# A change to a kernel

A Trainium2 kernel in raw Bass for eight cores. Each change is traced through the code before it is run; then its result is given, and at the end why.

## The inputs

From the reference program:

~~~python
kernel_name = 'mk_seq_preln_d1_jaxref_2048_65b3bd'
def setup_inputs(seed: int = 0):
    np.random.seed(seed)
    _w = jnp.asarray
    def _L0_attn_setup():
        import jax, jax.numpy as jnp
        import numpy as np
        BATCH, SEQ, D_MODEL, D_STATE = (4, 4096, 2048, 1024)
        key = jax.random.key(seed)
        kx, kb, kc = jax.random.split(key, 3)
        x = jax.random.normal(kx, (BATCH, SEQ, D_MODEL), dtype=jnp.float32)
        B = jax.random.normal(kb, (D_STATE, D_MODEL), dtype=jnp.float32) * 0.01
        C = jax.random.normal(kc, (D_MODEL, D_STATE), dtype=jnp.float32) * 0.01
        D = jnp.zeros((D_MODEL,), dtype=jnp.float32)
        return {'x': x, 'B': B, 'C': C, 'D': D}
    _L0_attn_in = _L0_attn_setup()
    def _L0_ffn_setup():
        import jax, jax.numpy as jnp
        import numpy as np
        DIM = 2048
        HID = 5632
        ZERO_POINT = 128.0
        def _qlinear(x, wq, scale):
            W = (wq.astype(jnp.float32) - ZERO_POINT) * scale[:, None]
            return jnp.einsum('bsd,hd->bsh', x, W)
        key = jax.random.key(seed)
        ks = jax.random.split(key, 7)
        B, S = (4, 2048)
        sg = jax.random.uniform(ks[1], (HID,)) * (0.02 / np.sqrt(DIM)) + 0.0001
        su = jax.random.uniform(ks[3], (HID,)) * (0.02 / np.sqrt(DIM)) + 0.0001
        sd = jax.random.uniform(ks[5], (DIM,)) * (0.02 / np.sqrt(HID)) + 0.0001
        return {'x': jax.random.normal(ks[0], (B, S, DIM), dtype=jnp.float32), 'wq_gate': jax.random.randint(ks[2], (HID, DIM), 0, 256, dtype=jnp.int32), 's_gate': sg, 'wq_up': jax.random.randint(ks[4], (HID, DIM), 0, 256, dtype=jnp.int32), 's_up': su, 'wq_down': jax.random.randint(ks[6], (DIM, HID), 0, 256, dtype=jnp.int32), 's_down': sd}
    _L0_ffn_in = _L0_ffn_setup()
    _d = {
        "L0_attn_x": _L0_attn_in["x"],
        "L0_attn_B": _L0_attn_in["B"],
        "L0_attn_C": _L0_attn_in["C"],
        "L0_attn_D": _L0_attn_in["D"],
        "L0_ffn_wq_gate": _L0_ffn_in["wq_gate"],
        "L0_ffn_s_gate": _L0_ffn_in["s_gate"],
        "L0_ffn_wq_up": _L0_ffn_in["wq_up"],
        "L0_ffn_s_up": _L0_ffn_in["s_up"],
        "L0_ffn_wq_down": _L0_ffn_in["wq_down"],
        "L0_ffn_s_down": _L0_ffn_in["s_down"],
    }
    _x0 = _d["L0_attn_x"]
    _d["L0_attn_x"] = jax.random.normal(jax.random.fold_in(jax.random.key(seed), 1), (16, 2048, 2048), dtype=_x0.dtype)
    del _x0
    return _d
~~~

## The kernel

This version passes the check below. Parts that the changes do not touch are left out, as marked.

~~~python
import numpy as np
import concourse.bass as bass
import concourse.mybir as mybir
from concourse.bass_utils import run_bass_kernel_spmd
from contextlib import ExitStack
F32 = mybir.dt.float32
BF16 = mybir.dt.bfloat16
FP16 = mybir.dt.float16
I32 = mybir.dt.int32
AF = mybir.ActivationFunctionType
ALU = mybir.AluOpType
NCORE = 8
TOK = 4096
D = 2048
NST = 1024
HID = 5632
DC = D // 128
NCH = NST // 128
HC = HID // 128
SL = 4
NBLK = TOK // 512
NT = TOK // 128
PT = 1024
NPASS = TOK // PT
GT = PT // 128
NSET = HC
# ... lines 27 to 33 stand in the diff
class Lane:
    def __init__(self, sem):
        self.sem = sem
        self.n = 0
class Stream:
    def __init__(self, sem):
        self.sem = sem
# ... lines 41 to 43 left out
    def wait(self, *tokens):
        for t in tokens:
            if t is None:
                continue
            if isinstance(t, list):
                self.wait(*t)
                continue
            sem, value = t
            if self.passed.get(sem.name, 0) >= value:
                continue
            self.passed[sem.name] = value
            self.ops.append(lambda e, s=sem, v=value: e.wait_ge(s, v))
    def do(self, fn, *tokens, mark=True):
        self.wait(*tokens)
        if not mark:
            self.ops.append(fn)
            return None
        self.n += 1
        self.ops.append(lambda e, f=fn: f(e).then_inc(self.sem, 1))
        return (self.sem, self.n)
    def dma(self, lane, fn, *tokens):
        self.wait(*tokens)
        lane.n += 16
        self.ops.append(lambda e, f=fn: f(e).then_inc(lane.sem, 16))
        return (lane.sem, lane.n)
# ... lines 69 to 71 left out
def build_nc():
    nc = bass.Bass("TRN2", target_bir_lowering=False)
    xin = nc.dram_tensor("xin", [TOK, D], F32, kind="ExternalInput").ap()
    wgi = nc.dram_tensor("wgi", [HC, 128, D], I32, kind="ExternalInput").ap()
    wui = nc.dram_tensor("wui", [HC, 128, D], I32, kind="ExternalInput").ap()
    wdi = nc.dram_tensor("wdi", [SL * 11, 128, D], I32, kind="ExternalInput").ap()
    bmi = nc.dram_tensor("bmi", [NCH, 128, D], F32, kind="ExternalInput").ap()
    cmi = nc.dram_tensor("cmi", [SL, 2, 128, D], F32, kind="ExternalInput").ap()
    sgc = nc.dram_tensor("sgc", [128, HC], F32, kind="ExternalInput").ap()
    suc = nc.dram_tensor("suc", [128, HC], F32, kind="ExternalInput").ap()
    sdb = nc.dram_tensor("sdb", [SL, 128, 512], F32, kind="ExternalInput").ap()
    dbc = nc.dram_tensor("dbc", [128, D], F32, kind="ExternalInput").ap()
    ident = nc.dram_tensor("ident", [128, 128], FP16, kind="ExternalInput").ap()
# ... lines 85 to 90 stand in the diff
        E = ctx.enter_context
        SGC = E(nc.sbuf_tensor("SGC", [128, HC], F32))
        SUC = E(nc.sbuf_tensor("SUC", [128, HC], F32))
        IDENT = E(nc.sbuf_tensor("IDENT", [128, 128], FP16))
        NEGH = E(nc.sbuf_tensor("NEGH", [128, 1], F32))
# ... lines 96 to 100 left out
        BNS = E(nc.sbuf_tensor("BNS", [128, 6, 4, 6], F32))
        BNA = E(nc.sbuf_tensor("BNA", [128, 6, 2], F32))
        with ExitStack() as actx:
            A = actx.enter_context
# ... lines 105 to 114 left out
            HFM1 = A(nc.sbuf_tensor("HFM1", [128, DC, 512], FP16))
            TDV = A(nc.sbuf_tensor("TDV", [128, 512], F32))
        with ExitStack() as sctx:
            BST = [sctx.enter_context(nc.sbuf_tensor(f"BSTP{i}", [128, 8 * 1024], F32))
                   for i in range(1)]
# ... lines 120 to 145 stand in the diff
            return Lane(E(nc.semaphore(name)))
        SP = Stream(E(nc.semaphore("SP_DONE")))
        ACT = Stream(E(nc.semaphore("ACT_DONE")))
        DVE = Stream(E(nc.semaphore("DVE_DONE")))
        POOL = Stream(E(nc.semaphore("POOL_DONE")))
        PE = Stream(E(nc.semaphore("PE_DONE")))
# ... lines 152 to 158 left out
        L_LQ = [lane(f"L_LQ{i}") for i in range(NLQ)]
        L_RING = [lane(f"L_RING{i}") for i in range(NRING)]
        L_IMG = [lane(f"L_IMG{i}") for i in range(NRING)]
        L_SET = [lane(f"L_SET{i}") for i in range(2)]
# ... lines 163 to 169 stand in the diff
        x1_stored = {}
        h2_stored = {}
        ln2_applied = {}
        tp_done = [None] * 4
        ln1_applied = {}
        ln1_rstd = {}
        dterm_done = {}
        b_cast = {}
        c_cast = {}
        mm_b_last = {}
# ... lines 180 to 189 left out
        def combine(col, j, *tokens):
            tok = DVE.do(lambda e: e.bn_aggr(BNA[:, j, :], BNS[:, j, :, :]), *tokens)
# ... lines 192 to 196 left out
        def rsqrt(col, *tokens):
            tok = POOL.do(lambda e: e.tensor_tensor(
# ... lines 199 to 201 left out
        def ln1_stats(gi):
            for c in range(4):
                tok = piece(gi % 2, c, gi % NX, x_loaded[gi])
# ... lines 205 to 218 left out
        def transpose_pe(gi):
            t = gi % 4
            for q in range(4):
                PE.wait(ln1_applied[gi], ident_loaded, bank_free[q])
# ... lines 223 to 240 left out
        def dterm_steps(quarters):
            mul_tok = {}
            def mul(i):
                gi, c = quarters[i]
                q = slice(c * 512, (c + 1) * 512)
                mul_tok[i] = POOL.do(lambda e: e.tensor_tensor(
                    TD[i % 2][:], HTM[gi % 4][:, q], DBC[:, q], ALU.mult),
                    ln1_applied[gi], dbc_loaded, td[i % 2])
            def add(i):
                gi, c = quarters[i]
                q = slice(c * 512, (c + 1) * 512)
                td[i % 2] = POOL.do(lambda e: e.tensor_tensor(
                    XT[gi % NX][:, q], XT[gi % NX][:, q], TD[i % 2][:], ALU.add), mul_tok[i])
                dterm_done[gi, c] = td[i % 2]
            def step(i):
                if i == 0:
                    mul(0)
                if i + 1 < len(quarters):
                    mul(i + 1)
                add(i)
            return [lambda i=i: step(i) for i in range(len(quarters))]
        tdv = [None]
        def dterm_dve(gi, c):
            q = slice(c * 512, (c + 1) * 512)
            tok = DVE.do(lambda e: e.tensor_tensor(
                TDV[:], HTM[gi % 4][:, q], DBC[:, q], ALU.mult), ln1_applied[gi], dbc_loaded, tdv[0])
            tdv[0] = DVE.do(lambda e: e.tensor_tensor(
                XT[gi % NX][:, q], XT[gi % NX][:, q], TDV[:], ALU.add), tok)
            dterm_done[gi, c] = tdv[0]
# ... lines 270 to 274 left out
        def mm_b(b, n):
            tok = None
            PE.wait(bank_free[n % 4], b_cast.get(n))
            if b < 2:
                PE.wait(*[hfm1_ready[4 * b + t, q] for t in range(4) for q in range(4)])
            else:
                PE.wait(*tp_done)
# ... lines 282 to 287 left out
        def mm_c(b, g, s, m, tanhs):
            bank = 4 + m % 4
            PE.wait(bank_free[bank])
            for n in range(NCH):
                PE.wait(tanhs[n], c_cast.get((s, n // 4)))
# ... lines 293 to 333 left out
        lq_user = [None] * NLQ
        lq_loaded = {}
        buf_free = {0: [], 1: [], "t": [], "g0": [], "g1": []}
        set_img = {}
        tile_img = {}
        prod = {}
        add_tok = {}
        slot_tok = {}
        ring_done = {}
        ring_img = {}
# ... lines 344 to 350 stand in the diff
                src = (wui if n % 2 else wgi)[2 * (n // 2) + k // 2, :, (k % 2) * 1024:(k % 2 + 1) * 1024]
            else:
                t, k = (i - 4 * NSET) // 2, i % 2
                src = wdi[t, :, k * 1024:(k + 1) * 1024]
            bf = lq_buf(i)
            lq_loaded[i] = (queue or SP).dma(
                L_LQ[bf], lambda e: e.dma_start(out=LQ[bf][:], in_=src), lq_user[bf],
                *buf_free["lq", max(bf, 2)])
# ... lines 359 to 363 left out
        def set_piece(n, k, engine):
            bf, i = n % 2, 4 * n + k
            before = {0: [3, "d2"], 1: [7], 2: [6], 3: [4, "d1"]}[k]
            tokens = [lq_loaded[i], set_img.get(n - 2), buf_free[bf]] + [
                prod.get((n - 2, x)) or add_tok.get((n - 2, x)) for x in before]
            dst, src = SETW[bf][:, k, :], LQ[lq_buf(i)][:]
# ... lines 370 to 377 left out
        def set_load(p, n):
            q, bf = NSET * p + n, n % 2
            tok = SP.dma(
                L_SET[bf], lambda e: e.dma_start(out=SETW[bf][:, 0:4, :], in_=gu_img[n]),
                set_img[n], prod.get((q - 2, 6)) if n >= 2 else None, *buf_free[bf])
            for k in range(4):
                slot_tok[q, k] = tok
        def set_add(p, n):
            q, bf = NSET * p + n, n % 2
            w = SETW[bf]
            def add(name, o, a, b, op, *tokens):
                add_tok[q, name] = DVE.do(lambda e: e.tensor_tensor(
                    w[:, o, :], w[:, a, :], w[:, b, :], op), *tokens)
                return add_tok[q, name]
# ... lines 392 to 401 left out
            else:
                w5 = add("w5", 5, 0, 3, ALU.add, s0, old[1], *buf_free[bf])
                add("w4", 4, 5, 1, ALU.add, w5, old[0])
                add("w6", 6, 5, 2, ALU.add, old[2])
                add_tok[q, "d1"] = add_tok[q, "d2"] = s0
# ... lines 407 to 418 stand in the diff
        def hs_add(p, step, *free):
            o, a, b, op = ((6, 1, 3, ALU.add), (1, 1, 0, ALU.subtract), (4, 0, 3, ALU.add),
                           (5, 0, 2, ALU.add), (2, 2, 3, ALU.subtract))[step]
            before = {1: [hs_ready.get((p, 6))], 2: [hs_ready.get((p, 5))]}.get(o, [])
# ... lines 423 to 429 stand in the diff
        mm_dn = {}
        def run_set(p, n):
# ... lines 432 to 438 stand in the diff
            def product(x):
                wa, hb = OPERANDS[x]
                b = BANK_OF[x]
                fresh = x in (5, 4, 1)
                if fresh:
                    PE.wait(bank_free[base + b])
                else:
                    PE.wait(*read[b])
                PE.wait(add_tok[q, NEED[x]] if x in NEED else slot_tok[q, wa])
                PE.wait(hs_ready.get((p, hb)), *hs_tile)
                for c in range(8):
                    tok = PE.do(lambda e, c=c: e.matmul(
                        bk[b], SETW[n % 2][:, wa, c * 128:(c + 1) * 128], HS[:, hb, c, :],
                        start=(fresh and c == 0), stop=(c == 7),
                        skip_group_check=not fresh), mark=(c == 7))
                prod[q, x] = tok
            def tt(out, in0, in1, op, *tokens):
                return DVE.do(lambda e: e.tensor_tensor(out[:], in0, in1[:], op), *tokens)
            def leave(hc, half, src, *tokens):
                col = h1 if half else h0
# ... lines 459 to 465 stand in the diff
                    ALU.mult, ALU.mult), *tokens, silu_tok[hc, half], su_loaded)
# ... lines 467 to 473 stand in the diff
                set_piece(n + 1, 1, ACT)
            product(4)
# ... lines 476 to 482 stand in the diff
            c12 = leave(i0, 1, bk[0], prod[q, 3])
            read[0] = [c12]
            if n + 1 < NSET:
                set_add(p, n + 1)
            product(2)
            v = tt(T1, T1[:], bk[1], ALU.subtract, prod[q, 2], u)
            c21 = leave(i1, 0, bk[1], prod[q, 2], v)
            bank_free[base + 1] = [v, c21]
# ... lines 491 to 501 stand in the diff
            if k >= NDT:
                return
            r = ring_of(k)
            free = [ring_done.get(r)] + buf_free[r // 3]
            if p == 0:
                i = 4 * NSET + 2 * k
                for h in range(2):
                    bf = lq_buf(i + h)
                    tok = DVE.do(lambda e, h=h, bf=bf: e.tensor_scalar(
# ... lines 511 to 517 left out
            else:
                tok = SP.dma(
                    L_RING[r], lambda e: e.dma_start(out=RING[r][:], in_=d_img[k]),
                    tile_img[k], *free)
            w_ready[k] = tok
        w_ready = {}
# ... lines 524 to 546 stand in the diff
        def load_b(n):
            b_loaded[n] = SP.dma(stage_lane[n], lambda e: e.dma_start(out=stage[n][:], in_=bmi[n]))
        def cast_b(n):
            b_cast[n] = DVE.do(lambda e: e.tensor_copy(
                WB[:, n, :, :], stage[n][:].rearrange("p (c m) -> p c m", c=DC)), b_loaded[n])
# ... lines 552 to 578 left out
        for step in dterm_steps([(t, c) for c in range(4) for t in range(4)]):
# ... lines 580 to 586 left out
        sg_loaded = (L_CON[1].sem, 16)
        su_loaded = (L_CON[2].sem, 16)
        dsteps = []
# ... lines 590 to 593 left out
        for b in range(NBLK):
            nb = b + 1
            more = nb < NBLK
            nxt = [4 * nb + t for t in range(4)]
            ahead = [4 * (b + 2) + t for t in range(4) if b + 2 < NBLK]
            tanhs = [None] * NCH
            if more and b > 0:
                if b == 1:
                    for g in range(4):
                        ln2_stats(0, g)
                for t in range(4 if b > 1 else 2):
                    ln1_stats(nxt[t])
            for n in range(NCH):
# ... lines 607 to 612 stand in the diff
                        dterm(4 if n < 6 else 0)
                elif b == 1:
                    if n in (1, 2, 4, 5):
                        ln2_apply(0, n - 1 - n // 4)
                        if n < 3:
# ... lines 618 to 629 left out
            if b == 0:
# ... lines 631 to 634 left out
                load_x(4, SP)
                load_x(5, SP)
            elif more:
                for t in range(1 if b == 1 else 3, 4):
# ... lines 639 to 651 stand in the diff
                    [(g, s) for g in range(4) for s in range(SL)]
            for m, (g, s) in enumerate(order):
                if b == 0 and g == 0 and s in (1, 2):
                    cast_c(2 * s + 2)
                    cast_c(2 * s + 3)
                    for i in (2 * s + 2, 2 * s + 3):
                        SP.wait(c_cast[s + 1, i % 2])
                        load_x(i + 2, SP)
                mm = mm_c(b, g, s, m, tanhs)
# ... lines 661 to 665 left out
                if 0 < b < NBLK - 1 and s == 2 and g > 0:
                    ln2_apply(b, g - 1)
                if s == SL - 1:
                    store_x1(b, g, ev)
# ... lines 670 to 686 stand in the diff
                if not more and m == 10:
                    set_add(0, 0)
            if b == 0:
                for t in range(5):
# ... lines 691 to 694 left out
                for g in range(4):
                    tile_ev[g] = evac_c(b, g, SL - 1, 12 + g, late_mm[g])
                    store_x1(b, g, tile_ev[g])
                dsteps += dterm_steps([(gi, c) for gi in nxt[:3] for c in range(4)])
                dterm(4)
# ... lines 700 to 708 stand in the diff
                    if p == 0:
                        set_piece(n + 1, 2, POOL)
                        set_piece(n + 1, 3, POOL)
                    else:
                        set_load(p, n + 1)
                run_set(p, n)
                if p == 0 and n < 8:
                    if n % 2 == 0:
# ... lines 717 to 744 stand in the diff
                    PE.wait(w_ready[k])
                    for x in range(4):
                        hc = 4 * j + x
                        PE.wait(gmul_tok[hc, g // 4])
                        tok = PE.do(lambda e, g=g, x=x, hc=hc, k=k: e.matmul(
                            PS[:, g, :], g_view(hc, slice(g * 128, (g + 1) * 128)),
# ... lines 751 to 798 stand in the diff
        @block.scalar
        def _(scalar):
            ACT.run(scalar)
        @block.vector
        def _(vector):
            DVE.run(vector)
        @block.gpsimd
        def _(gpsimd):
            POOL.run(gpsimd)
        @block.tensor
        def _(tensor):
            PE.run(tensor)
        return nc
def kernel(L0_attn_x, L0_attn_B, L0_attn_C, L0_attn_D,
# ... lines 813 to 815 left out
    B = np.ascontiguousarray(np.asarray(L0_attn_B, dtype=np.float32))
# ... lines 817 to 826 left out
    sdb = np.ascontiguousarray(np.broadcast_to(sd.reshape(SL, 1, 512), (SL, 128, 512)))
# ... lines 828 to 845 left out
    outs = [res.results[i]["out"] for i in range(NCORE)]
    return np.concatenate(outs, axis=0).reshape(16, 2048, 2048).astype(np.float32)
~~~

## The check

Each version is built for the chip and then run in the instruction-level simulator with its race detector on. The run must end, and the outputs must be finite and agree with the reference within bounds. A version can fail by a data race, a semaphore race, a deadlock, NaN or inf, wrong values, a read of memory that it has not written, or a refusal by the build. The simulator fills memory that was never written with NaN and refuses most reads of bytes that still belong to an earlier tile.

## Change 1, to the kernel above

~~~diff
--- before.py
+++ after.py
@@ -27,7 +27,8 @@
 NDT = SL * 11
 NX = 10
 NRING = 6
-NLQ = 5
+NLQ = 4
+NXS = 6
 NX1 = 8
 NTMP = 2
 EPS = 1e-5
@@ -85,6 +86,7 @@
     out = nc.dram_tensor("out", [TOK, D], F32, kind="ExternalOutput").ap()
     gu_img = nc.dram_tensor("gu_img", [NSET, 128, 4, 1024], FP16, kind="Internal").ap()
     d_img = nc.dram_tensor("d_img", [SL * 11, 128, D], BF16, kind="Internal").ap()
+    ds_img = nc.dram_tensor("ds_img", [2, 7, 128, HC // 2, 512], BF16, kind="Internal").ap()
     x1_d = nc.dram_tensor("x1_d", [TOK, D], F32, kind="Internal").ap()
     h2_d = nc.dram_tensor("h2_d", [TOK, D], FP16, kind="Internal").ap()
     with ExitStack() as ctx:
@@ -120,26 +122,46 @@
             BST = [sctx.enter_context(nc.sbuf_tensor(f"BST{i}", [128, D], F32))
                    for i in range(4)]
         with ExitStack() as rctx:
-            R = []
+            RING, SDT = [], []
             for i in range(2):
-                R += [rctx.enter_context(nc.sbuf_tensor(f"RING{i}_{j}", [128, D], BF16))
-                      for j in range(3)]
-                rctx.enter_context(nc.sbuf_tensor(f"RINGP{i}", [128, 1024], BF16))
-        RING = R
+                RING += [rctx.enter_context(nc.sbuf_tensor(f"RING{i}_{j}", [128, D], BF16))
+                         for j in range(3)]
+                SDT.append(rctx.enter_context(nc.sbuf_tensor(f"SDT{i}", [128, 512], F32)))
         SETW = [E(nc.sbuf_tensor(f"SETW{i}", [128, 7, 1024], FP16)) for i in range(2)]
+        TP = [None] * 8
+        def tp_over(i, j):
+            with ExitStack() as tctx:
+                for k in range(i, j):
+                    TP[k] = tctx.enter_context(nc.sbuf_tensor(f"TP{k}", [128, 512], F32))
+        tp_over(0, 2)
         LQA = E(nc.sbuf_tensor("LQA", [128, 1024], I32))
         GFM = [E(nc.sbuf_tensor("GFM0", [128, HC // 2, PT], BF16))]
-        X1S = [E(nc.sbuf_tensor(f"X1S{i}", [128, 512], F32)) for i in range(NX1)]
-        with ExitStack() as qctx:
-            LQD = qctx.enter_context(nc.sbuf_tensor("LQD", [128, 1024], I32))
+        with ExitStack() as xctx:
+            X1S = [xctx.enter_context(nc.sbuf_tensor(f"X1S{i}", [128, 512], F32))
+                   for i in range(NX1)]
+        with ExitStack() as xctx:
+            JW = [xctx.enter_context(nc.sbuf_tensor(f"JW{i}", [128, 4, 512], BF16))
+                  for i in range(2)]
+            JS = [xctx.enter_context(nc.sbuf_tensor(f"JS{i}", [128, 2, 512], BF16))
+                  for i in range(4)]
+        with ExitStack() as xctx:
+            xctx.enter_context(nc.sbuf_tensor("X1SP", [128, 6 * 512], F32))
+            LQD = xctx.enter_context(nc.sbuf_tensor("LQD", [128, 1024], I32))
+        E(nc.sbuf_tensor("X1SR", [128, NX1 * 512], F32))
         GFM.append(E(nc.sbuf_tensor("GFM1", [128, HC // 2, PT], BF16)))
-        with ExitStack() as tctx:
-            TMP = [tctx.enter_context(nc.sbuf_tensor(f"TMP{i}", [128, 512], F32))
-                   for i in range(NTMP)]
-        LQC = E(nc.sbuf_tensor("LQC", [128, 1024], I32))
+        with ExitStack() as xctx:
+            JS.append(xctx.enter_context(nc.sbuf_tensor("JS4", [128, 2, 512], BF16)))
+        tp_over(6, 8)
+        TMP = [TP[6], TP[7]]
+        E(nc.sbuf_tensor("TPR", [128, 1024], F32))
+        with ExitStack() as xctx:
+            GY = xctx.enter_context(nc.sbuf_tensor("GY", [128, HC // 2, 512], BF16))
+            xctx.enter_context(nc.sbuf_tensor("GYP", [128, 5 * 1024], BF16))
+            GX = xctx.enter_context(nc.sbuf_tensor("GX", [128, HC // 2, 512], BF16))
         HS = E(nc.sbuf_tensor("HS", [128, 7, 8, 512], FP16))
+        tp_over(2, 6)
         LQB = [E(nc.sbuf_tensor(f"LQB{i}", [128, 1024], I32)) for i in range(2)]
-        LQ = [LQA, LQB[0], LQB[1], LQD, LQC]
+        LQ = [LQA, LQB[0], LQB[1], LQD]
         SDP = E(nc.sbuf_tensor("SDP", [128, 512], F32))
         PS = E(nc.psum_tensor("PS", [128, 8, 512], F32))
         def lane(name):
@@ -163,7 +185,10 @@
         L_SIMG = [lane(f"L_SIMG{i}") for i in range(2)]
         L_X1 = [lane(f"L_X1_{i}") for i in range(NX1)]
         L_OUT = [lane(f"L_OUT{i}") for i in range(NX1)]
-        L_SD = lane("L_SD")
+        L_SD = [lane(f"L_SD{i}") for i in range(2)]
+        L_OUTP = [lane(f"L_OUTP{i}") for i in range(NXS)]
+        L_JW = [lane(f"L_JW{i}") for i in range(2)]
+        L_JS = [lane(f"L_JS{i}") for i in range(7)]
         block = E(nc.Block())
         bank_free = [None] * 8
         x_loaded = {}
@@ -344,7 +369,7 @@
         def lq_buf(i):
             if i >= 4 * NSET:
                 return (i - 4 * NSET) % 3
-            return 4 if i % 4 == 3 and i >= 40 else i % 4
+            return i % 4
         def load_lq(i, queue=None):
             if i < 4 * NSET:
                 n, k = i // 4, i % 4
@@ -407,12 +432,12 @@
         NEED = {5: "w4", 1: "w5", 2: "w6", 7: "d1", 6: "d2"}
         hs_ready = {}
         hs_tile = [None] * GT
-        def load_h2(p, tiles, *free):
+        def load_h2(p, tiles, queue, *free):
             for g in tiles:
                 gi, th = GT * p + g, g // 4
                 dst = HS[:, 2 * th:2 * th + 2, :, (g % 4) * 128:(g % 4 + 1) * 128].rearrange(
                     "p s c m -> p (s c) m")
-                hs_tile[g] = SP.dma(
+                hs_tile[g] = queue.dma(
                     L_TPH[g], lambda e, gi=gi, dst=dst: e.dma_start(
                         out=dst, in_=h2_d[gi * 128:(gi + 1) * 128, :], transpose=True),
                     h2_stored[gi], *free)
@@ -423,7 +448,7 @@
             hs_ready[p, o] = DVE.do(lambda e: e.tensor_tensor(
                 HS[:, o, :, :], HS[:, a, :, :], HS[:, b, :, :], op), *hs_tile, *before, *free)
         def g_view(hc, col):
-            return GFM[hc // 22][:, hc % 22, col]
+            return GFM[hc % 2][:, hc // 2, col]
         silu_tok = {}
         gmul_tok = {}
         t_user = {}
@@ -432,7 +457,8 @@
             q, j, up = NSET * p + n, n // 2, n % 2
             i0, i1 = 2 * j, 2 * j + 1
             base = 3 * (n % 2)
-            T0, T1 = X1S[2 * (n % 3)], X1S[2 * (n % 3) + 1]
+            t0, t1 = (min(p, 1), 2 * (n % 3)), (min(p, 1), 2 * (n % 3) + 1)
+            T0, T1 = (X1S, TP)[t0[0]][t0[1]], (X1S, TP)[t1[0]][t1[1]]
             bk = [PS[:, base + i, :] for i in range(3)]
             h0, h1 = slice(0, 512), slice(512, 1024)
             read = {}
@@ -459,7 +485,7 @@
                 if not up:
                     silu_tok[hc, half] = ACT.do(lambda e: e.activation(
                         g_view(hc, col), src, AF.Silu, scale=SGC[:, hc:hc + 1]),
-                        *tokens, mm_dn.get(p - 1), *buf_free["g0" if hc < 22 else "g1"])
+                        *tokens, mm_dn.get(p - 1), *buf_free["g0" if hc % 2 == 0 else "g1"])
                     return silu_tok[hc, half]
                 gmul_tok[hc, half] = DVE.do(lambda e: e.scalar_tensor_tensor(
                     g_view(hc, col), src, SUC[:, hc:hc + 1], g_view(hc, col),
@@ -467,7 +493,7 @@
                 return gmul_tok[hc, half]
             product(5)
             s5 = ACT.do(lambda e: e.activation(T0[:], bk[0], AF.Copy), prod[q, 5],
-                        t_user.get(2 * (n % 3)), *buf_free["t"])
+                        t_user.get(t0), *buf_free["t"])
             read[0] = [s5]
             if p == 0 and n + 1 < NSET and n > 0:
                 set_piece(n + 1, 0, ACT)
@@ -476,7 +502,7 @@
             d = tt(T0, bk[1], T0, ALU.subtract, prod[q, 4], s5)
             read[1] = [d]
             product(1)
-            u = tt(T1, bk[2], T0, ALU.add, prod[q, 1], d, t_user.get(2 * (n % 3) + 1),
+            u = tt(T1, bk[2], T0, ALU.add, prod[q, 1], d, t_user.get(t1),
                    *buf_free["t"])
             read[2] = [u]
             product(3)
@@ -491,11 +517,11 @@
             product(7)
             c11 = tt(T0, bk[2], T0, ALU.add, prod[q, 7], u)
             bank_free[base + 2] = c11
-            t_user[2 * (n % 3)] = leave(i0, 0, T0[:], c11)
+            t_user[t0] = leave(i0, 0, T0[:], c11)
             product(6)
             c22 = tt(T1, bk[0], T1, ALU.add, prod[q, 6], v)
             bank_free[base] = c22
-            t_user[2 * (n % 3) + 1] = leave(i1, 1, T1[:], c22)
+            t_user[t1] = leave(i1, 1, T1[:], c22)
         def ring_of(k):
             return k % NRING if k < 42 else k - 39
         def get_tile(p, k):
@@ -524,23 +550,236 @@
         x1_ready = {}
         x1_out = {}
         tmp_user = [None] * NTMP
-        def load_x1(e_):
-            if e_ >= NPASS * SL * GT:
-                return
-            p, s, g = e_ // (SL * GT), (e_ // GT) % SL, e_ % GT
-            gi = GT * p + g
-            x1_ready[e_] = ACT.dma(
-                L_X1[e_ % NX1], lambda e: e.dma_start(
-                    out=X1S[e_ % NX1][:],
-                    in_=x1_d[gi * 128:(gi + 1) * 128, s * 512:(s + 1) * 512]),
-                x1_stored[gi], x1_out.get(e_ - NX1), *(t_user.values() if s == 0 else ()))
-        sd_ready = {}
-        sd_used = {}
-        def load_sd(i):
-            if i >= NPASS * SL:
-                return
-            sd_ready[i] = ACT.dma(
-                L_SD, lambda e: e.dma_start(out=SDP[:], in_=sdb[i % SL]), sd_used.get(i - 1))
+        def load_x1(slot, gi, s, *free):
+            x1_ready[slot] = ACT.dma(
+                L_X1[slot], lambda e: e.dma_start(
+                    out=X1S[slot][:], in_=x1_d[gi * 128:(gi + 1) * 128, s * 512:(s + 1) * 512]),
+                x1_stored[gi], x1_out.get(slot), *free)
+        def store_out(queue, slot, gi, s, tok):
+            x1_out[slot] = queue.dma(
+                (L_OUTP if queue is POOL else L_OUT)[slot], lambda e: e.dma_start(
+                    out=out[gi * 128:(gi + 1) * 128, s * 512:(s + 1) * 512], in_=X1S[slot][:]), tok)
+        def load_sd(i, dst, s, *free):
+            return ACT.dma(L_SD[i], lambda e: e.dma_start(out=dst[:], in_=sdb[s]), *free)
+        js_tok = {}
+        js_read = [None, None]
+        SUMS = {1: (0, 0, 1, 1, ALU.add), 3: (1, 0, 1, 1, ALU.subtract),
+                4: (0, 1, 0, 0, ALU.subtract), 6: (0, 0, 1, 0, ALU.add), 7: (0, 1, 1, 1, ALU.add)}
+        def job_load(u, *free):
+            for i in range(2):
+                k = (2 * (u // 11) + i) * 11 + u % 11
+                js_read[i] = SP.dma(
+                    L_JW[i], lambda e, i=i, k=k: e.dma_start(
+                        out=JW[i][:].rearrange("p c m -> p (c m)"), in_=d_img[k]),
+                    tile_img[k], *free, *[js_tok.get((u - 1, x)) for x in range(1, 8)])
+        def job_sum(u):
+            jj, j = u // 11, u % 11
+            def half(i, odd):
+                return JW[i][:, odd::2, :]
+            for n, x in enumerate((1, 3, 4, 6, 7)):
+                i0, o0, i1, o1, op = SUMS[x]
+                tok = DVE.do(lambda e, n=n, i0=i0, o0=o0, i1=i1, o1=o1, op=op: e.tensor_tensor(
+                    JS[n][:], half(i0, o0), half(i1, o1), op), *js_read, js_tok.get((u - 1, x)))
+                js_tok[u, x] = POOL.dma(L_JS[n], lambda e, n=n, x=x: e.dma_start(
+                    out=ds_img[jj, x - 1, :, 2 * j:2 * j + 2, :], in_=JS[n][:]), tok)
+            for x, i, odd in ((2, 0, 0), (5, 1, 1)):
+                js_tok[u, x] = POOL.dma(L_JS[5 + i], lambda e, x=x, i=i, odd=odd: e.dma_start(
+                    out=ds_img[jj, x - 1, :, 2 * j:2 * j + 2, :], in_=half(i, odd)), js_read[i])
+        PRODUCTS = [(0, x) for x in (3, 4, 5, 2, 1, 6, 7)] + [(1, x) for x in (7, 6, 1, 5, 2, 3, 4)]
+        GSUM = {5: (0, 0, 1, 0, ALU.add), 2: (0, 1, 1, 1, ALU.add), 1: (0, 0, 1, 1, ALU.add),
+                6: (0, 1, 0, 0, ALU.subtract), 7: (1, 0, 1, 1, ALU.subtract)}
+        GSUM_AT = {0: (2, 3), 3: (4,), 4: (5,), 5: (6,), 8: (9,), 9: (10,), 10: (11,)}
+        GSUM_FREE = {2: None, 3: None, 4: 2, 5: 3, 6: 4, 9: 7, 10: 8, 11: 9}
+        def down_products(p):
+            more = p + 1 < NPASS
+            last = prod[NSET * p + NSET - 1, 6]
+            g_done = (DVE.sem, DVE.n)
+            h0, h1 = slice(0, 512), slice(512, 1024)
+            gsum_tok = {}
+            done = {}
+            ring_at = {}
+            tiles = [(i, c0) for i in range(14) for c0 in range(0, 22, 4)]
+            tp_use = [None] * 8
+            bank_read = {}
+            out_n = [0]
+            sd_tok = {0: load_sd(0, SDP, 0, sd_last[0]), 1: load_sd(1, SDT[1], 1, *buf_free[1])}
+            SD = {0: SDP, 1: SDT[1]}
+            outs = []
+            for i, cells in ((2, "12"), (3, "21"), (5, "22"), (6, "11"), (12, "12 22"), (13, "21 11")):
+                for g in range(4):
+                    for cell in cells.split():
+                        outs.append((GT * p + 4 * (cell[0] == "2") + g,
+                                     2 * (i > 7) + (cell[1] == "2")))
+            def x1_ahead(n, *free):
+                if n < len(outs):
+                    load_x1(n % NXS, *outs[n], *free)
+            def get(t):
+                if t >= len(tiles):
+                    return
+                i, c0 = tiles[t]
+                jj, x = PRODUCTS[i]
+                nc_ = min(4, 22 - c0)
+                r = t % NRING
+                w_ready[t] = SP.dma(
+                    L_RING[r], lambda e: e.dma_start(
+                        out=RING[r][:, 0:nc_ * 512].rearrange("p (c m) -> p c m", c=nc_),
+                        in_=ds_img[jj, x - 1, :, c0:c0 + nc_, :]),
+                    ring_at.get(t - NRING), *buf_free[r // 3],
+                    *[js_tok[11 * jj + j, x] for j in range(c0 // 2, (c0 + nc_) // 2)])
+            def gsum(i):
+                x = PRODUCTS[i][1]
+                dst = (GX, GY)[i % 2 if i < 7 else (i + 1) % 2]
+                a, ta, b, tb, op = GSUM[x]
+                free = done[GSUM_FREE[i]] if GSUM_FREE[i] is not None else last
+                for h in range(2):
+                    cs = slice(11 * h, 11 * h + 11)
+                    gsum_tok[i, h] = DVE.do(lambda e, cs=cs: e.tensor_tensor(
+                        dst[:, cs, :], GFM[a][:, cs, (h0, h1)[ta]], GFM[b][:, cs, (h0, h1)[tb]],
+                        op), free, g_done)
+            def operand(i, c, g):
+                x = PRODUCTS[i][1]
+                if x == 3:
+                    return GFM[0][:, c, g * 128:(g + 1) * 128], gmul_tok[2 * c, 0]
+                if x == 4:
+                    return GFM[1][:, c, 512 + g * 128:512 + (g + 1) * 128], gmul_tok[2 * c + 1, 1]
+                k = i if (i, 0) in gsum_tok else {7: 6, 8: 5}[i]
+                buf = (GX, GY)[i % 2 if i < 7 else (i + 1) % 2]
+                return buf[:, c, g * 128:(g + 1) * 128], gsum_tok[k, c // 11]
+            def product(i):
+                base = 4 * (i % 2)
+                fresh = i not in (2, 3, 6, 9, 12, 13)
+                mm = {}
+                groups = [[0], [1], [2], [3], [4, 5]]
+                if not more and i == 13:
+                    groups = [[0, 1, 2, 3, 4, 5]]
+                for grp in groups:
+                    for g in range(4):
+                        bank = base + g
+                        for gt in grp:
+                            t = 6 * i + gt
+                            c0 = tiles[t][1]
+                            if gt == 0:
+                                PE.wait(bank_free[bank] if fresh else bank_read[bank])
+                            PE.wait(w_ready[t])
+                            for c in range(c0, min(c0 + 4, 22)):
+                                lhs, ready = operand(i, c, g)
+                                PE.wait(ready)
+                                tok = PE.do(lambda e, lhs=lhs, t=t, c=c, c0=c0, bank=bank: e.matmul(
+                                    PS[:, bank, :], lhs,
+                                    RING[t % NRING][:, (c - c0) * 512:(c - c0 + 1) * 512],
+                                    start=(fresh and c == 0), stop=(c == 21),
+                                    skip_group_check=not fresh),
+                                    mark=(c == min(c0 + 4, 22) - 1))
+                        mm[g] = tok
+                    for gt in grp:
+                        ring_at[6 * i + gt] = tok
+                        ring_done[(6 * i + gt) % NRING] = tok
+                    for gt in grp:
+                        if not (i == 13 and gt > 0 and len(grp) > 2):
+                            get(6 * i + gt + 5)
+                done[i] = tok
+                return mm
+            def dve(out_, in0, in1, op, *tokens):
+                return DVE.do(lambda e: e.tensor_tensor(out_, in0, in1, op), *tokens)
+            def leave(i, src, tok, use):
+                n = out_n[0]
+                out_n[0] += 1
+                gi, s = outs[n]
+                slot = n % NXS
+                sdt = SD[s % 2]
+                t = n % NTMP
+                if use is None:
+                    src_s = X1S[6 + t]
+                    scaled = dve(src_s[:], src, sdt[:], ALU.mult, tok, sd_tok[s % 2], tmp_user[t])
+                else:
+                    src_s = TP[use]
+                    scaled = dve(src_s[:], src_s[:], sdt[:], ALU.mult, tok, sd_tok[s % 2])
+                sd_last[s % 2] = scaled
+                eng = DVE if not more and i == 13 and use is None else POOL
+                added = eng.do(lambda e: e.tensor_tensor(
+                    X1S[slot][:], src_s[:], X1S[slot][:], ALU.add), scaled, x1_ready[slot])
+                if use is None:
+                    tmp_user[t] = added
+                else:
+                    tp_use[use] = added
+                store_out(ACT if eng is DVE else POOL, slot, gi, s, added)
+                ahead.append(n + NXS)
+                return scaled
+            def reads(i, mm):
+                for g in range(4):
+                    bank = 4 * (i % 2) + g
+                    ps = PS[:, bank, :]
+                    a, b = 2 * g, 2 * g + 1
+                    A, B = TP[a], TP[b]
+                    if i in (0, 7):
+                        tok = ACT.do(lambda e, A=A, ps=ps: e.activation(A[:], ps, AF.Copy), mm[g],
+                                     tp_use[a], *([] if i else tp_first))
+                        bank_read[bank] = tp_use[a] = tok
+                        continue
+                    if i == 1:
+                        tok = tp_use[a] = dve(A[:], A[:], ps, ALU.add, mm[g], tp_use[a])
+                    elif i == 2:
+                        c12 = leave(i, ps, mm[g], None)
+                        tok = tp_use[b] = dve(B[:], A[:], ps, ALU.subtract, tp_use[a], *tp_first)
+                    elif i == 3:
+                        c21 = leave(i, ps, mm[g], None)
+                        tok = tp_use[a] = dve(A[:], A[:], ps, ALU.subtract, tp_use[a], tp_use[b], c21)
+                    elif i == 4:
+                        tok = tp_use[a] = dve(A[:], A[:], ps, ALU.add, mm[g], tp_use[a])
+                    elif i in (5, 6):
+                        u, U = ((a, A), (b, B))[i == 6]
+                        tok = tp_use[u] = dve(U[:], U[:], ps, ALU.add, mm[g], tp_use[u])
+                        leave(i, None, tok, u)
+                    elif i == 8:
+                        tok = tp_use[a] = dve(A[:], ps, A[:], ALU.subtract, mm[g], tp_use[a])
+                    elif i == 9:
+                        tok = tp_use[b] = ACT.do(lambda e, B=B, ps=ps: e.activation(
+                            B[:], ps, AF.Copy), mm[g], tp_use[b])
+                        tok = tp_use[a] = dve(A[:], A[:], ps, ALU.add, tok, tp_use[a])
+                    elif i in (10, 11):
+                        tok = tp_use[b] = dve(B[:], B[:], ps, ALU.subtract, mm[g], tp_use[b])
+                        tok = tp_use[a] = dve(A[:], A[:], ps, ALU.subtract, tp_use[a])
+                    else:
+                        u, U = ((a, A), (b, B))[i == 13]
+                        leave(i, ps, mm[g], None)
+                        tok = tp_use[u] = dve(U[:], U[:], ps, ALU.add, tp_use[u])
+                        leave(i, None, tok, u)
+                    bank_read[bank] = bank_free[bank] = tok
+            for n in range(NXS):
+                x1_ahead(n, *x1_first)
+            for t in range(5):
+                get(t)
+            ahead = []
+            for i in range(14):
+                for k in GSUM_AT.get(i, ()):
+                    gsum(k)
+                if more and i == 12:
+                    for step in range(5):
+                        hs_add(p + 1, step, done[11])
+                mm = product(i)
+                if i < 12:
+                    for n in ahead:
+                        x1_ahead(n)
+                    ahead.clear()
+                if more and i == 13:
+                    buf_free[0] = [ring_done[r] for r in range(3)]
+                    set_load(p + 1, 0)
+                    set_add(p + 1, 0)
+                reads(i, mm)
+                if i >= 12:
+                    for n in ahead:
+                        x1_ahead(n)
+                    ahead.clear()
+                if i == 6:
+                    for j in range(2):
+                        sd_tok[j] = load_sd(j, SD[j], 2 + j, sd_last[j])
+                if more and i == 10:
+                    load_h2(p + 1, range(GT), SP, done[10], last)
+            mm_dn[p] = done[13]
+            if more:
+                buf_free[1] = [ring_done[r] for r in range(3, 6)] + [sd_last[1]]
+                set_load(p + 1, 1)
+                buf_free["t"] = [tp_use[i] for i in range(6)]
         stage = [BST[0], BST[1], BST[2], BST[3], XT[6], XT[7], XT[8], XT[9]]
         stage_lane = [L_BST[0], L_BST[1], L_BST[2], L_BST[3], L_X[6], L_X[7], L_X[8], L_X[9]]
         b_loaded = {}
@@ -607,6 +846,12 @@
                 if b > 1:
                     if n == (4 if b == 2 else 1):
                         ln2_apply(b - 1, 3)
+                    if b == NBLK - 2 and n == 3:
+                        load_h2(0, range(4), SP, *[x1_stored[gi] for gi in (22, 23)],
+                                *[ln2_applied[gi] for gi in (22, 23)])
+                    if not more and n in (4, 5, 6):
+                        hs_add(0, n - 2, x1_stored[26], x1_stored[27],
+                               ln2_applied[26], ln2_applied[27])
                     if more and n in (2, 4, 6):
                         ln1_apply(nxt[n // 2 - 1])
                         dsteps += dterm_steps([(nxt[n // 2 - 1], c) for c in range(4)])
@@ -639,13 +884,13 @@
                     ln1_apply(nxt[t])
                 for t in range(4):
                     transpose_h1(nxt[t], SP)
-                dsteps += dterm_steps([(gi, c) for gi in (nxt[:3] if b == 1 else nxt[3:])
-                                       for c in range(4)])
+                if b == 1:
+                    dsteps += dterm_steps([(gi, c) for gi in nxt[:3] for c in range(4)])
                 for gi in ahead[:2]:
                     load_x(gi, SP)
             else:
                 buf_free["lq", 2] = buf_free[0] = buf_free[1] = [mm_b_last[b]]
-                buf_free["lq", 3] = [dterm_done[NT - 1, 3], dterm_done[NT - 1, 2]]
+                buf_free["lq", 3] = [dterm_done[NT - 2, 3], dterm_done[NT - 2, 2]]
                 for i in range(4):
                     load_lq(i, ACT)
             order = [(g, s) for s in range(SL) for g in range(4)] if b == 0 else \
@@ -670,17 +915,16 @@
                     if 0 < b < NBLK - 1:
                         ln2_stats(b, g)
                 dterm(1)
-                if b == 1 and m in (3, 6, 9, 12):
-                    dterm_dve(11, m // 3 - 1)
+                if more and b > 0 and m in (3, 6, 9, 12):
+                    dterm_dve(nxt[3], m // 3 - 1)
                 if b > 0 and m in (9, 13):
                     for gi in ahead[m // 4:m // 4 + 1]:
                         load_x(gi, SP)
                 if b == NBLK - 2 and m == 11:
-                    load_h2(0, range(GT), *[x1_stored[gi] for gi in range(22, 26)],
-                            *[ln2_applied[gi] for gi in range(22, 26)])
-                if not more and m in (3, 6, 9, 12, 15):
-                    hs_add(0, m // 3 - 1, mm_b_last[b], x1_stored[26], x1_stored[27],
-                           ln2_applied[26], ln2_applied[27])
+                    load_h2(0, range(4, 8), SP, *[x1_stored[gi] for gi in (24, 25)],
+                            *[ln2_applied[gi] for gi in (24, 25)])
+                if not more and m in (3, 6):
+                    hs_add(0, m // 3 - 1, mm_b_last[b])
                 if not more and m in (4, 13):
                     for k in range(4):
                         set_piece(m // 13, k, ACT if k < 2 else POOL)
@@ -700,9 +944,11 @@
             elif b == 1:
                 dterm(16)
         b = NBLK - 1
-        last_dterm = dterm_done[NT - 1, 3]
+        last_dterm = [dterm_done[NT - 2, 3], dterm_done[NT - 2, 2], dterm_done[NT - 1, 3]]
         buf_free["t"] = [last_dterm, *tp_done]
         buf_free["g0"] = [mm_c_last[b], last_dterm, tp_done[0], sg_loaded]
+        buf_free["g1"] = [last_dterm]
+        sd_last = {0: None, 1: None}
         for p in range(NPASS):
             for n in range(NSET):
                 if 1 < n + 1 < NSET:
@@ -717,28 +963,33 @@
                         ln2_stats(b, n // 2)
                     else:
                         ln2_apply(b, n // 2)
-                if p == 0 and n == 8:
-                    buf_free["lq", 4] = [x1_stored[NT - 1], ln2_applied[NT - 1]]
-                    load_lq(43)
-                if p == 0 and n == 12:
+                if p == 0 and n == 7:
                     buf_free["g1"] = [last_dterm, h2_stored[NT - 1], h2_stored[NT - 2]] + [
-                        x1_stored[gi] for gi in range(NT - 4, NT)] + [
-                        ln2_applied[NT - 1], lq_user[3]]
+                        x1_stored[gi] for gi in range(NT - 4, NT)] + [ln2_applied[NT - 1]]
+                if p == 1:
+                    if n % 2 == 0:
+                        job_load(n // 2, *(x1_first if n == 0 else []))
+                    else:
+                        job_sum(n // 2)
             buf_free["t"] = []
             buf_free["g0"] = buf_free["g1"] = []
             for bf in range(2):
                 q = NSET * p + NSET - 2 + bf
                 buf_free[bf] = [prod[q, 6]] + ([set_img[NSET - 2 + bf]] if p == 0 else [])
             ring_done.clear()
+            if p > 0:
+                x1_first = [js_tok[21, x] for x in range(1, 8)] if p == 1 else []
+                tp_first = list(t_user.values())
+                down_products(p)
+                continue
             for i in range(NX1):
-                load_x1(SL * GT * p + i)
-            load_sd(SL * p)
+                load_x1(i, i, 0, list(t_user.values()), lq_user[3])
+            sd_tok = load_sd(0, SDP, 0)
             for k in range(5):
                 get_tile(p, k)
             last = prod[NSET * p + NSET - 1, 6]
             for k in range(NDT):
                 s, j = k // 11, k % 11
-                sid = SL * p + s
                 for g in range(GT):
                     if j == 0:
                         PE.wait(bank_free[g])
@@ -751,48 +1002,43 @@
                             RING[ring_of(k)][:, x * 512:(x + 1) * 512],
                             start=(hc == 0), stop=(hc == HC - 1)), mark=(x == 3))
                     if j == 10:
-                        e_ = GT * sid + g
-                        t = e_ % NTMP
+                        t = g % NTMP
                         bank_free[g] = DVE.do(lambda e, g=g, t=t: e.tensor_tensor(
                             TMP[t][:], PS[:, g, :], SDP[:], ALU.mult),
-                            tok, sd_ready[sid], tmp_user[t])
-                        tmp_user[t] = POOL.do(lambda e, e_=e_, t=t: e.tensor_tensor(
-                            X1S[e_ % NX1][:], TMP[t][:], X1S[e_ % NX1][:], ALU.add),
-                            bank_free[g], x1_ready[e_])
-                        gi = GT * p + g
-                        x1_out[e_] = ACT.dma(
-                            L_OUT[e_ % NX1], lambda e, e_=e_, gi=gi, s=s: e.dma_start(
-                                out=out[gi * 128:(gi + 1) * 128, s * 512:(s + 1) * 512],
-                                in_=X1S[e_ % NX1][:]), tmp_user[t])
+                            tok, sd_tok, tmp_user[t], ln2_applied[NT - 1], x1_stored[NT - 1])
+                        tmp_user[t] = POOL.do(lambda e, g=g, t=t: e.tensor_tensor(
+                            X1S[g][:], TMP[t][:], X1S[g][:], ALU.add),
+                            bank_free[g], x1_ready[g])
+                        store_out(ACT, g, g, s, tmp_user[t])
                 ring_done[ring_of(k)] = tok
                 mm_dn[p] = tok
-                if p + 1 < NPASS and k < GT:
-                    load_h2(p + 1, [k], last)
+                if k < GT:
+                    load_h2(p + 1, [k], ACT, last)
                 if k + 5 < 42:
                     get_tile(p, k + 5)
                 elif k in (39, 40):
                     get_tile(p, k + 3)
                 if j == 10:
-                    sd_used[sid] = bank_free[GT - 1]
+                    sd_last[0] = bank_free[GT - 1]
                     if s + 1 < SL:
-                        load_sd(sid + 1)
+                        sd_tok = load_sd(0, SDP, s + 1, sd_last[0])
                         for i in range(GT):
-                            load_x1(GT * (sid + 1) + i)
-                if p + 1 < NPASS:
-                    if k in (12, 13, 14, 15, 16):
-                        hs_add(p + 1, k - 12, last)
-                    if k == 41:
-                        buf_free[0] = [ring_done[r] for r in range(3)] + [
-                            ring_img.get(r) for r in range(3)]
-                        set_load(p + 1, 0)
-                        set_add(p + 1, 0)
-            if p + 1 < NPASS:
-                buf_free[1] = [ring_done[r] for r in range(3, 6)] + [
-                    ring_img.get(r) for r in range(3, 6)]
-                buf_free["t"] = [x1_out[SL * GT * (p + 1) - NX1 + i] for i in range(6)]
-                set_load(p + 1, 1)
-                ring_img.clear()
-        ACT.wait(*[(L_OUT[i].sem, L_OUT[i].n) for i in range(NX1)])
+                            load_x1(i, i, s + 1)
+                if k in (12, 13, 14, 15, 16):
+                    hs_add(p + 1, k - 12, last)
+                if k == 41:
+                    buf_free[0] = [ring_done[r] for r in range(3)] + [
+                        ring_img.get(r) for r in range(3)]
+                    set_load(p + 1, 0)
+                    set_add(p + 1, 0)
+            buf_free[1] = [ring_done[r] for r in range(3, 6)] + [
+                ring_img.get(r) for r in range(3, 6)]
+            buf_free["t"] = lq_user[:3]
+            x1_first = [x1_out[i] for i in range(NX1)] + tmp_user
+            tmp_user = [None] * NTMP
+            set_load(p + 1, 1)
+            ring_img.clear()
+        ACT.wait(*[(lane_.sem, lane_.n) for lane_ in L_OUT + L_OUTP])
         @block.sync
         def _(sync):
             SP.run(sync)
~~~

### Trace

1. The diff in order.
 - Constants: `NLQ` 5→4, new `NXS = 6`. New DRAM tensor `ds_img`.
 - SBUF: `RINGP` becomes `SDT`. `TP[0:2]` lies on `LQA`, `TP[2:6]` on `LQB`, `TP[6:8]` on `TPR`. `JW`, `JS[0:4]` and `LQD` lie over `X1S`, and `GX`, `GY` over `HS`. `LQC` goes.
 - Lanes: `L_SD` doubled; new `L_OUTP`, `L_JW`, `L_JS`.
 - `load_h2` takes a queue. `g_view` splits by parity. Set temporaries come from `TP` when p>0.
 - New `job_load`, `job_sum` and `down_products` replace the down matmuls for p>0.
 - Late attention: `hs_add` and `load_h2` move earlier, and the dterm of tile 31 goes to DVE.
 - p=0 keeps the old down loop with fixed slots.

2. Space. `RINGP` and `SDT` are both 2048 B per partition. `X1SR` is 16384 B. Its three overlays are 8·2048, 2·4096+4·2048, and 12288+4096, all 16384. `TPR` is 4096, equal to the removed `LQC`. `GY`+`GYP`+`GX` = 22528+10240+22528 = 55296, inside `HS` at 57344. `TP[2:6]` = 8192 = the two `LQB`. The layout does not grow.

3. Is the algebra right? With `a` as inner parity and `ta` as token half, `GSUM` gives 5=A11+A12, 2=A21+A22, 1=A11+A22, 6=A21−A11, 7=A12−A22. `SUMS` gives 1=B11+B22, 3=B12−B22, 4=B21−B11, 6=B11+B12, 7=B21+B22, with B11 and B22 copied for 2 and 5. These are Strassen's products. First half: i=2 accumulates M5 onto M3 (C12) and i=3 M2 onto M4 (C21). `A` ends as M3−M2+M1+M6 and `B` as M4−M5+(M1+M7). Second half: before i=12 `A`=M6+M1−M5−M2, and adding M5+M3 gives C22. `B`=M1+M7−M5−M2, and adding M2+M4 gives C11. The values agree.

4. PSUM. i=0 uses banks 0-3 and i=1 banks 4-7. Non-fresh products 2, 3, 6, 9, 12, 13 wait `bank_read[bank]` and use `start=False`, so they add where the bits remain set. At i=9 ACT copies the bank and DVE then waits on `tok`, so the two engines do not collide in it.

5. `GX`/`GY`. GX serves 2, 4, 6, 7, 9, 11; GY serves 3, 5, 8, 10. The sums for 4, 5, 6, 9, 10, 11 wait `done` of 2, 3, 4, 7, 8, 9, each the previous reader of that buffer. `load_h2` writes `HS` slots 0-3, bytes 0 to 32768, after `done[10]`, GY's last reader. `hs_add` waits `done[11]`, GX's last.

6. `JS[4]` lies on `TP[6]`, which ACT writes at i=0, g=3, with no js token in that call. The ACT stream has already waited `*x1_first`, holding `js_tok[21, 1..7]`, in the preceding `x1_ahead` calls. DVE's first `X1S[6+t]` write comes at i=2, after a matmul that waited on ACT's i=0 read, so it follows too.

7. Attention tail. `load_h2` of tiles 0-3 at b=6, n=3 needs `ln2_applied[23]`, set at n=1. `hs_add` steps 2, 3, 4 then 0, 1 remain valid: step 4 changes slot 2 in place after step 3 read it, and steps 0 and 1 read slots 0, 1, 3. What sits under the first bytes of `GFM1` and the new `LQD` is in left-out lines, so no finding rests there.

8. `X1S` slots in `down_products`. `leave` uses `slot = n % NXS`, six slots. The start loads n=0..5 by `for n in range(NXS): x1_ahead(n, ...)`. Each `leave` does `ahead.append(n + NXS)`, and the loads are issued when `ahead` is walked. Does a load for n always come before `leave` n?
 - i=2: `leave` 0-3, `ahead`=[6..9], walked at i=3 before `reads(3)`.
 - i=3: uses 4-7, with 6 and 7 loaded. `ahead`=[10..13], walked at i=4.
 - i=5: uses 8-11, loaded. `ahead`=[14..17], walked at i=6.
 - i=6: uses 12-15, loaded. `ahead`=[18..21], walked at i=7.
 - i=7..11: no leaves, so the highest loaded n is 21.

9. i=12. `outs` has "12 22", and `reads(12)` calls `leave(i, ps, ...)` and `leave(i, None, ...)` for each of four g. That is eight leaves, n=16..23. For i>=12 the walk is under `if i >= 12:` after `reads(i, mm)`. So n=22 and n=23 (g=3) run with no load issued for them. Their slots are 4 and 5, which n=16 and n=17 (g=0) used.

10. Does any wait cover it? For n=22 the Pool add `X1S[slot][:], src_s[:], X1S[slot][:]` waits `scaled` and `x1_ready[4]`. The latter is still the load for n=16, already passed. The store of n=16 is `store_out(POOL, 4, ...)`, a DMA reading `X1S[4]`, whose token is `x1_out[4]`. Only `load_x1` waits that token, and no `load_x1(4)` lies between. Both are issued from the Pool queue, but the Trainium skill's DMA page gives only the completion semaphore as proof that a DMA has finished. `scaled` for n=22 waits `mm[3]`, `sd_tok[s % 2]` and `tmp_user[0]`, none of which waited for the store of n=16 on `L_OUTP[4]`. So the add for n=22 overwrites bytes the store of n=16 may still read. Slot 5 is alike.

11. Could the numbers survive? The add for n=22 takes the finished output of n=16 as its residual, so output 22 is also wrong in value. After `reads(12)`, `ahead`=[22..29] loads slots 4, 5, 0..5. The load for 22 lands uselessly in slot 4, and the load for 28 follows on the same lane `L_X1[4]` with no new wait, because `x1_out[4]` has not changed. Two DMAs write the same bytes unordered.

12. i=13 makes eight more leaves, n=24..31, with loads up to 29. n=30 and 31 reuse slots 0 and 1 of n=24 and 25 in the same way.

13. Weighing. The algebra, banks, `GX`/`GY` and `JW`/`JS` hold. The slot rotation fails on every schedule: eight leaves at i=12 against six slots and a refill only afterwards. It is first met in p=1, as an unordered Pool write against the output DMA's read of `X1S[4]`. Wrong residuals would show only at the end. The forecast is a data race.

Verdict before the run: it fails with a data race (chance of passing: 4 in 100).

### Result

The version failed with a data race.

~~~text
RaceCondition: Single-core race (core 0)
WRITE(X1S4) without proper synchronization with prior op READ(X1S4) that updates L_OUTP4 to 48, but this WRITE only waited on L_OUTP4 >= 32. The prior op is SDMA packets on SWDGE queue 0 (qPoolDynamic) engines 0,1,2,3,4,5,6,7,8,9,10,11,12,13,14,15 (#258 on engine 0).
Prior Instruction I-12338 :  PL DMACopy out=[dt.float32@out_set+2098688:[[2048, 128], [1, 512]]] in=[dt.float32@X1S4_set:[[512, 128], [1, 512]]] queue=qPoolDynamic mode=Copy oob_is_err=True cce_op=AluOpType.bypass single_packet=False ant_dge_precooked=False  update:S[L_OUTP4]+=16
Current Instruction I-12365 :  PL TensorTensor out=[dt.float32@X1S4_set:[[512, 128], [1, 512]]] in=[dt.float32@X1S6_set:[[512, 128], [1, 512]], dt.float32@X1S4_set:[[512, 128], [1, 512]]] op=AluOpType.add  update:S[POOL_DONE]++1
~~~

## Trying a fix

Steps 9 and 10 found it: `L_OUTP4` reaches 48 with the store of n=16, I-12338; I-12365 is the add for n=22, which saw only 32. Each late leave must refill its slot at once. Last pass, `i == 13`: `get(83)` likewise follows its use; move it ahead.

~~~diff
--- before.py
+++ after.py
@@ -653,4 +653,5 @@
                 if not more and i == 13:
                     groups = [[0, 1, 2, 3, 4, 5]]
+                    get(6 * i + 5)
                 for grp in groups:
                     for g in range(4):
@@ -676,5 +677,5 @@
                         ring_done[(6 * i + gt) % NRING] = tok
                     for gt in grp:
-                        if not (i == 13 and gt > 0 and len(grp) > 2):
+                        if not (i == 13 and len(grp) > 2):
                             get(6 * i + gt + 5)
                 done[i] = tok
@@ -704,5 +705,8 @@
                     tp_use[use] = added
                 store_out(ACT if eng is DVE else POOL, slot, gi, s, added)
-                ahead.append(n + NXS)
+                if i < 12:
+                    ahead.append(n + NXS)
+                else:
+                    x1_ahead(n + NXS)
                 return scaled
             def reads(i, mm):
@@ -767,8 +771,4 @@
                     set_add(p + 1, 0)
                 reads(i, mm)
-                if i >= 12:
-                    for n in ahead:
-                        x1_ahead(n)
-                    ahead.clear()
                 if i == 6:
                     for j in range(2):
~~~

Load n+6 now follows store n and precedes leave n+6, whose add waits `x1_ready`. ACT waits only on earlier work, so no cycle appears. In the last pass tile 83 is loaded once `ring_at[77]` is reached, before `PE.wait(w_ready[83])` is written, where a stale token stood. No buffer is added. Passes 2 and 3 have never run, so a hidden reuse across passes remains the main risk. Chance of passing: 82 in 100.

The patched version passed the check.

The run confirms that with all four hunks the check passes, so the race of slot 4 is gone; the program was not run on a chip. The patch cures the fault and gives up no part of the change. The first two hunks, for tile 83, had no run of their own. "Each late leave must refill its slot at once" is too strong: n=26 to 31 load nothing, and a load has only to be issued before the leave six later.

## Why change 1 failed

The Trainium skill's DMA page decides it: only the full completion semaphore shows that a DMA has finished, and sharing the Pool queue does not. Before the change each strip used its eight slots once, and every reload waited `x1_out.get(e_ - NX1)` and was issued before the next strip's adds.

For tile 83 the rule is that a stored token does not vouch for a load issued after the one that set it. `w_ready[83]` still held the token of p=2, so PE could read slot 5 of the ring with tile 77 in it.

A chip would be harmed. The store may read overwritten bytes, and whatever the timing, output 22 would add its product onto output 16 instead of its residual (not run).

The trace in hindsight. The trace's forecast was right, and steps 9 and 10 decided it. Steps 11 and 12, twin loads and n=30, 31 in slots 0 and 1, have the same cause, and the patched version has neither.

The trace never followed the `RING` loads. In p=3, product 13 runs as one group of six tiles and waits `w_ready[83]` before `get(83)` is called: a second, later fault, which the first race kept from being reached. The patched version mends both. Step 7 left the bytes under `GFM1` and `LQD` open because lines are left out; the failing result does not settle that, but the patched version keeps the same layout and passed the check.

To carry over. When buffers rotate and their refills are queued in a list walked once per stage, count the uses per stage against the slots: more uses than slots before a walk means a slot is reused without its reload and without the wait on its store.
